# A change to a kernel

A Trainium2 kernel in Tile for eight cores. Each change is traced through the code before it is run; then its result is given, and at the end why.

## The inputs

From the reference program:

~~~python
kernel_name = 'mk_decoder_preln_d1_seqx_r8_3c7f6a'
~~~

The reference program's inputs, by name, type and shape, before any split over the cores:

~~~text
x: bfloat16 [64, 128, 128]
ctx_1024: bfloat16 [64, 77, 128]
L0_attn_Wq: bfloat16 [128, 128]
L0_attn_bq: bfloat16 [128]
L0_attn_Wk: bfloat16 [128, 128]
L0_attn_bk: bfloat16 [128]
L0_attn_Wv: bfloat16 [128, 128]
L0_attn_bv: bfloat16 [128]
L0_attn_Wo: bfloat16 [128, 128]
L0_attn_bo: bfloat16 [128]
L0_xattn_Wq: bfloat16 [16, 128, 8]
L0_xattn_bq: bfloat16 [16, 8]
L0_xattn_Wk: bfloat16 [16, 128, 8]
L0_xattn_bk: bfloat16 [16, 8]
L0_xattn_Wv: bfloat16 [16, 128, 8]
L0_xattn_bv: bfloat16 [16, 8]
L0_xattn_Wo: bfloat16 [128, 128]
L0_xattn_bo: bfloat16 [128]
L0_ffn_router_w: bfloat16 [128, 8]
L0_ffn_up_w: bfloat16 [7, 128, 512]
L0_ffn_gate_w: bfloat16 [7, 128, 512]
L0_ffn_down_w: bfloat16 [7, 512, 128]
L0_ffn_shared_up_w: bfloat16 [128, 512]
L0_ffn_shared_gate_w: bfloat16 [128, 512]
L0_ffn_shared_down_w: bfloat16 [512, 128]
~~~

## The kernel

This version passes the check below.

~~~python
import numpy as np
import ml_dtypes
import concourse.bass as bass
from concourse import mybir
from concourse.libnrt import get_dma_mask_from_physical, logical_to_physical_core_id, PhysicalAddress
BF = mybir.dt.bfloat16
F32 = mybir.dt.float32
I32 = mybir.dt.int32
U16 = mybir.dt.uint16
ACT = mybir.ActivationFunctionType
OP = mybir.AluOpType
AX = mybir.AxisListType
PSUM = bass.MemoryType.PSUM
ALL = ("core_a", "core_b", "hbm")
NB, S, D, H, DH, T = 8, 128, 128, 16, 8, 77
NE, HID = 8, 512
RW = 132
NOV = 7
SCALE = DH ** -0.5
SHIFT = 32.0
BOUND2 = ((74.0 + SHIFT) / SCALE) ** 2
def input_shard_spec():
    return {"x": (ALL, None, None), "ctx_1024": (ALL, None, None)}
def _consts():
    p = np.arange(128)
    d = p % 8
    ident = np.eye(128, dtype=np.float32)
    rot_t = np.zeros((128, 128), np.float32)
    for e in range(128):
        if e % 8 < 4:
            rot_t[e + 4, e] = -1.0
        else:
            rot_t[e - 4, e] = 1.0
    tri = np.triu(np.ones((128, 128), np.float32), 1)
    blk = (p[:, None] // 8 == p[None, :] // 8).astype(np.float32)
    cb = np.concatenate([ident, rot_t, tri, blk], 1).astype(ml_dtypes.bfloat16)
    inv = 1.0 / 10000.0 ** ((d % 4).astype(np.float32) / 4.0)
    ang = inv[:, None].astype(np.float32) * np.arange(128, dtype=np.float32)[None, :]
    hm = np.stack([(p % 32) // 8 == j for j in range(4)], 1).astype(np.float32)
    cf = np.concatenate([np.cos(ang), np.sin(ang), hm], 1).astype(np.float32)
    e8, s7 = np.arange(8.0), np.arange(7.0)
    rows = [1024 * e8, 8 - e8,
            np.tile(128 * (s7 + 1), (7, 1)).ravel(),
            (np.arange(7)[None, :] <= np.arange(6)[:, None]).ravel() * 1.0,
            np.repeat(s7, 6),
            128 * (1 + s7)]
    row = np.concatenate(rows)
    cr = np.concatenate([np.tile(row, (128, 1)), p[:, None] + 128.0 * e8[None, :]], 1).astype(np.float32)
    ci = np.tile(np.arange(1024, dtype=np.float16), (128, 1))
    return cb, cf, cr, ci
def kernel(tc, ins, outs):
    nc = tc.nc
    out = outs[0]
    cb_np, cf_np, cr_np, ci_np = _consts()
    NR = cr_np.shape[1]
    cb_d = nc.inline_tensor(cb_np, name="cst_b")
    cf_d = nc.inline_tensor(cf_np, name="cst_f")
    cr_d = nc.inline_tensor(cr_np, name="cst_r")
    ci_d = nc.inline_tensor(ci_np, name="cst_i")
    disp = nc.dram_tensor("disp", [NE * 1024, RW], U16)
    from contextlib import ExitStack
    with ExitStack() as es:
        cp = es.enter_context(tc.tile_pool(name="const", bufs=1))
        wk = es.enter_context(tc.tile_pool(name="work", bufs=2))
        x_sb = cp.tile([128, NB, D], BF, name="x_sb")
        xr = ins["x"][:, :, :].rearrange("b s d -> s b d")
        cb = cp.tile([128, 512], BF, name="cb")
        cf = cp.tile([128, 260], F32, name="cf")
        wq = cp.tile([128, 4, 128], BF, name="wq")
        brow = cp.tile([1, 8, 128], BF, name="brow")
        ctx_sb = cp.tile([T, NB, D], BF, name="ctx_sb")
        xw = cp.tile([128, 4, 128], BF, name="xw")
        rw = cp.tile([128, NE], BF, name="rw")
        upw = cp.tile([128, NE, HID], BF, name="upw")
        gtw = cp.tile([128, NE, HID], BF, name="gtw")
        dnw = cp.tile([128, NE, 4, D], BF, name="dnw")
        def row(eng, i, ap):
            eng.dma_start(brow[:, i], ap.rearrange("(o d) -> o d", o=1))
        crow = cp.tile([128, 2, 128], BF, name="crow")
        rrow = cp.tile([128, 4, 128], BF, name="rrow")
        nc.vector.memset(rrow[:], 0.0)
        ones256 = cp.tile([128, 256], BF, name="ones256")
        nc.vector.memset(ones256[:], 1.0)
        nc.vector.memset(crow[:], 0.0)
        nc.sync.dma_start(wq[:, 0], ins["L0_attn_Wq"][:, :])
        nc.scalar.dma_start(cb[:, 0:256], cb_d[:, 0:256])
        nc.sync.dma_start(x_sb[:, 0:2], xr[:, 0:2])
        nc.scalar.dma_start(wq[:, 1], ins["L0_attn_Wk"][:, :])
        nc.sync.dma_start(rrow[0:1, 2], ins["L0_attn_bq"][:].rearrange("(o d) -> o d", o=1))
        nc.scalar.dma_start(x_sb[:, 2:8], xr[:, 2:8])
        nc.sync.dma_start(rrow[0:1, 3], ins["L0_attn_bk"][:].rearrange("(o d) -> o d", o=1))
        nc.scalar.preload_act_table_set("natural_log_exp_and_others")
        nc.sync.dma_start(cf[:], cf_d[:, :])
        nc.sync.dma_start(cb[:, 256:512], cb_d[:, 256:512])
        nc.sync.dma_start(wq[:, 2], ins["L0_attn_Wv"][:, :])
        nc.sync.dma_start(wq[:, 3], ins["L0_attn_Wo"][:, :])
        nc.sync.dma_start(ctx_sb[:], ins["ctx_1024"][:, :, :].rearrange("b s d -> s b d"))
        row(nc.sync, 5, ins["L0_xattn_bk"][:, :].rearrange("h k -> (h k)"))
        row(nc.sync, 2, ins["L0_attn_bv"][:])
        nc.sync.dma_start(crow[1:2, 0], ins["L0_attn_bo"][:].rearrange("(o d) -> o d", o=1))
        for i, n in enumerate(["Wk", "Wv", "Wq"]):
            nc.gpsimd.dma_start(xw[:, (i + 1) % 3].rearrange("d (h k) -> d h k", h=H), ins["L0_xattn_" + n][:, :, :].rearrange("h d k -> d h k"))
        for i, n in ((4, "bq"), (6, "bv")):
            row(nc.sync, i, ins["L0_xattn_" + n][:, :].rearrange("h k -> (h k)"))
        nc.sync.dma_start(crow[1:2, 1], ins["L0_xattn_bo"][:].rearrange("(o d) -> o d", o=1))
        nc.sync.dma_start(xw[:, 3], ins["L0_xattn_Wo"][:, :])
        nc.sync.dma_start(rw[:], ins["L0_ffn_router_w"][:, :])
        cr = cp.tile([128, NR], F32, name="cr")
        nc.sync.dma_start(cr[:], cr_d[:, :])
        zz = cp.tile([128, 14 * RW], U16, name="zz")
        nc.gpsimd.memset(zz[:], 0)
        for i in range(4):
            nc.sync.dma_start(disp[i * 1792:(i + 1) * 1792, :].rearrange("(p j) c -> p (j c)", p=128), zz[:])
        nc.sync.dma_start(gtw[:, 7], ins["L0_ffn_shared_gate_w"][:, :])
        nc.sync.dma_start(upw[:, 7], ins["L0_ffn_shared_up_w"][:, :])
        nc.sync.dma_start(dnw[:, 7], ins["L0_ffn_shared_down_w"][:, :].rearrange("(c h) d -> h c d", h=128))
        nc.sync.dma_start(gtw[:, 0:7], ins["L0_ffn_gate_w"][:, :, :].rearrange("e d h -> d e h"))
        nc.sync.dma_start(upw[:, 0:7], ins["L0_ffn_up_w"][:, :, :].rearrange("e d h -> d e h"))
        for e in range(7):
            nc.sync.dma_start(dnw[:, e], ins["L0_ffn_down_w"][e, :, :].rearrange("(c h) d -> h c d", h=128))
        ci = cp.tile([128, 1024], mybir.dt.float16, name="ci")
        nc.sync.dma_start(ci[:], ci_d[:, :])
        ident, rot2, ones_r = cb[:, 0:128], cb[:, 0:256], ones256[:, 0:128]
        rot_t, tri = cb[:, 128:256], cb[:, 256:384]
        offs = np.cumsum([0, 8, 8, 49, 42, 42, 7, 8])
        c_reg, c_ramp, c_thr, c_le, c_s, c_row, c_tok = [cr[:, offs[i]:offs[i + 1]] for i in range(7)]
        csT, hm = cf[:, 0:256].rearrange("p (z s) -> p z s", z=2), cf[:, 256:260]
        blk = cb[:, 384:512]
        wT = cp.tile([128, 6, 128], BF, name="wT")
        bcol = cp.tile([128, 8], F32, name="bcol")
        bcb = cp.tile([128, 6], BF, name="bcb")
        x1 = cp.tile([128, NB, D], F32, name="x1")
        x2 = cp.tile([128, NB, D], F32, name="x2")
        yT = cp.tile([128, 3, NB * S], BF, name="yT")
        vm = cp.tile([128, NB, H, 9], BF, name="vm")
        kT = cp.tile([128, NB * S], BF, name="kT")
        qbd = cp.tile([128, 2, 4, NB * S], BF, name="qbd")
        ctxT = cp.tile([128, NB * T], BF, name="ctxT")
        kxT = cp.tile([128, NB * T], BF, name="kxT")
        vx = cp.tile([T, NB, H, 9], BF, name="vx")
        rls = cp.tile([128, 8, 2, H], F32, name="rls")
        warm = cp.tile([128, 128], BF, name="warm")
        nc.vector.memset(warm[:], 0.0)
        gb = cp.tile([128, 8], F32, name="gb")
        kxm = cp.tile([128, 1], F32, name="kxm")
        half = cp.tile([128, 2], F32, name="half")
        nc.gpsimd.memset(half[:], -0.5)
        eps = cp.tile([128, 1], F32, name="eps")
        nc.vector.memset(eps[:], 1e-5)
        nc.vector.memset(vm[:, :, :, 8:9], 1.0)
        nc.vector.memset(vx[:, :, :, 8:9], 1.0)
        stage = cp.tile([128, 8, NB * D], BF, name="stage")
        with tc.tile_pool(name="pt", bufs=1, space=PSUM) as pt, tc.tile_pool(name="spool", bufs=2, space=PSUM) as spool, \
                tc.tile_pool(name="opool", bufs=1, space=PSUM) as opool, tc.tile_pool(name="fpool", bufs=1, space=PSUM) as fpool, tc.tile_pool(name="ppool", bufs=8) as ppool, tc.tile_pool(name="hp", bufs=6) as hp:
            one11 = ones256[0:1, 0:1]
            def bias_cols(ps, lo, idx):
                for i, bi in enumerate(idx):
                    nc.tensor.matmul(ps[:, lo + i:lo + i + 1], brow[:, bi], one11, start=True, stop=True)
            def wprep_qk():
                wps = pt.tile([128, 512], F32, name="wps", tag="pa")
                nc.tensor.matmul(wps[:, 0:256], wq[:, 0], rot2, start=True, stop=True)
                nc.tensor.matmul(wps[:, 256:512], wq[:, 1], rot2, start=True, stop=True)
                fill(4)
                nc.scalar.copy(wT[:, 0:2].rearrange("p a b -> p (a b)"), wps[:, 0:256])
                nc.vector.tensor_copy(wT[:, 2:4].rearrange("p a b -> p (a b)"), wps[:, 256:512])
                b_ = rrow[0:1, 2:4].rearrange("p w (h z d) -> p (w h) z d", z=2, d=4)
                r_ = rrow[0:1, 0:2].rearrange("p w (h z d) -> p (w h) z d", z=2, d=4)
                nc.gpsimd.tensor_scalar(r_[:, :, 0], b_[:, :, 1], -1.0, 1.0, op0=OP.mult, op1=OP.mult)
                nc.gpsimd.tensor_copy(r_[:, :, 1], b_[:, :, 0])
            fpt = [fpool.tile([128, 512], F32, name="fp", tag="fp")]
            wtile = fpt[0][:, 384:512]
            def fill(n):
                for i in range(n):
                    nc.tensor.matmul(wtile, warm[:], warm[:], start=True, stop=True)
            def wprep_vo():
                wps = pt.tile([128, 512], F32, name="wps2", tag="pa")
                nc.tensor.matmul(wps[:, 0:128], wq[:, 2], ident, start=True, stop=True)
                nc.tensor.matmul(wps[:, 128:256], wq[:, 3], ident, start=True, stop=True)
                nc.scalar.copy(wT[:, 4:6].rearrange("p a b -> p (a b)"), wps[:, 0:256])
            def wprep_x1():
                bps = pt.tile([128, 512], F32, name="bps2", tag="pa")
                bias_cols(bps, 0, [4, 2, 6])
                late.append(lambda: nc.scalar.copy(bcol[:, 4:5], bps[:, 0:1]))
                late.append(lambda: nc.scalar.copy(bcb[:, 4:6], bps[:, 1:3]))
            def wprep_x2():
                bps = pt.tile([128, 512], F32, name="bps3", tag="pa")
                nc.tensor.matmul(bps[0:1, 0:128], bcb[:, 4:5], wT[:, 5], start=True, stop=True)
                nc.tensor.matmul(bps[0:1, 128:256], bcb[:, 5:6], xw[:, 3], start=True, stop=True)
                late.append(lambda: nc.scalar.copy(crow[0:1].rearrange("p a b -> p (a b)"), bps[0:1, 0:256]))
            def ln_stats(src, ps, fin=True):
                n = 2 * len(ps)
                mv = wk.tile([128, 6, 2], F32, name="mv", bufs=6)
                st = wk.tile([128, 6, 6], F32, name="st", bufs=4)
                for i in range(n):
                    nc.vector.bn_stats(st[:, i], src[:, 2 * ps[0] + i])
                for i in range(n):
                    nc.vector.bn_aggr(mv[:, i], st[:, i])
                rstd = wk.tile([128, 6], F32, name="rstd", bufs=6)
                if fin:
                    ln_rstd(mv, rstd, n)
                return mv, rstd
            def ln_parts(src, p):
                mv = wk.tile([128, 6, 2], F32, name="mv", bufs=6)
                st = wk.tile([128, 6, 6], F32, name="st", bufs=4)
                rstd = wk.tile([128, 6], F32, name="rstd", bufs=6)
                nc.vector.bn_stats(st[:, 0], src[:, 2 * p])
                return [lambda: nc.vector.bn_stats(st[:, 1], src[:, 2 * p + 1]), lambda: nc.vector.bn_aggr(mv[:, 0], st[:, 0]),
                        lambda: nc.vector.bn_aggr(mv[:, 1], st[:, 1])], (mv, rstd)
            def ln_rstd(mv, rstd, n=2):
                lv = wk.tile([128, 6], F32, name="lv", bufs=4)
                nc.scalar.activation(lv[:, 0:n], mv[:, 0:n, 1], ACT.Ln, bias=eps[:])
                nc.scalar.activation(rstd[:, 0:n], lv[:, 0:n], ACT.Exp, scale=-0.5)
            def ln_rstd_pool(mv, rstd):
                ve = wk.tile([128, 2], F32, name="ve", bufs=4)
                nc.gpsimd.tensor_scalar(ve[:], mv[:, 0:2, 1], 1e-5, 1.0, op0=OP.add, op1=OP.mult)
                nc.gpsimd.tensor_tensor(rstd[:, 0:2], ve[:], half[:], op=OP.pow)
            def ln_y(src, p, mv, rstd, o, eng, y=None):
                if y is None:
                    y = wk.tile([128, 2, D], BF, name="y", bufs=4)
                if eng == "pool":
                    nm = wk.tile([128, 2], F32, name="nm", bufs=4)
                    nc.gpsimd.tensor_scalar(nm[:], mv[:, o:o + 2, 0], -1.0, 1.0, op0=OP.mult, op1=OP.mult)
                for i in range(2):
                    if eng == "pool":
                        nc.gpsimd.tensor_scalar(y[:, i], src[:, 2 * p + i], nm[:, i:i + 1], rstd[:, o + i:o + i + 1], op0=OP.add, op1=OP.mult)
                    else:
                        nc.vector.tensor_scalar(y[:, i], src[:, 2 * p + i], mv[:, o + i, 0:1], rstd[:, o + i:o + i + 1], op0=OP.subtract, op1=OP.mult)
                return y
            def ln_tp(y, eng):
                tp = pt.tile([128, 512], BF, name="tp", tag="pa" if eng == "act" else "pd")
                for i in range(2):
                    nc.tensor.transpose(tp[:, i * 128:(i + 1) * 128], y[:, i, 0:D], ident)
                return tp
            late = []
            def flush():
                for f in late:
                    f()
                del late[:]
            def ln_t(y, p, ph, eng):
                tp = ln_tp(y, eng)
                dst = yT[:, ph, p * 256:(p + 1) * 256]
                if eng == "act":
                    late.append(lambda: nc.scalar.copy(dst, tp[:, 0:256]))
                else:
                    nc.vector.tensor_copy(dst, tp[:, 0:256])
            def masks(ph, p, qr, hv, npool=0):
                for j in range(4):
                    qo = qbd[:, ph, j, p * 256:(p + 1) * 256]
                    if j < npool:
                        nc.gpsimd.tensor_scalar(qo, qr[:], hv[:, j:j + 1], 1.0, op0=OP.mult, op1=OP.mult)
                    else:
                        nc.vector.tensor_scalar(qo, qr[:], hv[:, j:j + 1], None, op0=OP.mult)
            def square(sq, src, eng):
                eng.tensor_tensor(sq, src, src, op=OP.mult)
            def guard(ph, p, qr, sq, npool=0, between=()):
                n = 2 - ph
                np_ = pt.tile([128, n, 256], F32, name="n2", tag="pd")
                nc.tensor.matmul(np_[:].rearrange("p a q -> p (a q)"), blk, sq[:, 0:n].rearrange("p a q -> p (a q)"), start=True, stop=True)
                mq = wk.tile([128, 2], F32, name="mq", bufs=3)
                nc.vector.tensor_reduce(mq[:, 0:n], np_[:], axis=AX.X, op=OP.max)
                fs = list(between)
                if fs:
                    fs.pop(0)()
                g_ = gb[:, 4 * ph + p:4 * ph + p + 1]
                nc.vector.tensor_tensor(g_, mq[:, 0:1], kxm[:] if ph else mq[:, 1:2], op=OP.mult)
                if fs:
                    fs.pop(0)()
                hv = wk.tile([128, 4], F32, name="hv", bufs=3)
                nc.vector.scalar_tensor_tensor(hv[:], g_.to_broadcast([128, 4]), BOUND2, hm, op0=OP.is_le, op1=OP.mult)
                if fs:
                    fs.pop(0)()
                masks(ph, p, qr, hv, npool)
            def proj(p, w, tag="pd"):
                ps = slice(p * 256, (p + 1) * 256)
                qp = pt.tile([128, 2, 256], F32, name="qp", tag=tag)
                for z in range(2):
                    nc.tensor.matmul(qp[:, z], rrow[:, w if z else 2 + w], ones256[:], start=True, stop=False)
                    nc.tensor.matmul(qp[:, z], wT[:, 2 * w + z], yT[:, 0, ps], start=False, stop=True)
                return qp
            def rope(p, w, qp, dst):
                tt = wk.tile([128, 2, 256], BF, name="tt", bufs=4)
                nc.vector.tensor_tensor(tt[:].rearrange("p z (b s) -> p z b s", b=2), qp[:].rearrange("p z (b s) -> p z b s", b=2),
                                        csT.unsqueeze(2).to_broadcast([128, 2, 2, 128]), op=OP.mult)
                nc.vector.tensor_tensor(dst, tt[:, 0], tt[:, 1], op=OP.add)
            def query(p):
                return wk.tile([128, 256], BF, name="qr", bufs=4), wk.tile([128, 2, 256], BF, name="sq", bufs=4)
            def keys(p):
                return kT[:, p * 256:(p + 1) * 256]
            def prep_v(p):
                vp = pt.tile([128, 2, 128], F32, name="vp", tag="pa")
                for i in range(2):
                    nc.tensor.matmul(vp[:, i], yT[:, 0, (2 * p + i) * 128:(2 * p + i + 1) * 128], wT[:, 4], start=True, stop=True)
                late.append(lambda: nc.scalar.copy(vm[:, 2 * p:2 * p + 2, :, 0:8].rearrange("p b h d -> p (b h) d"), vp[:].rearrange("p b (h d) -> p (b h) d", h=H)))
            def xproj(p, qr):
                qp = pt.tile([128, 256], F32, name="xqp", tag="pd")
                nc.tensor.matmul(qp[:], xw[:, 0], yT[:, 1, p * 256:(p + 1) * 256], start=True, stop=True)
                nc.vector.tensor_scalar(qr[:], qp[:], bcol[:, 4:5], None, op0=OP.add)
            def ctx_s():
                prep["sqk"] = wk.tile([128, NB * T], BF, name="sqk", bufs=1)
                prep["mk"] = wk.tile([128, 2], F32, name="mk", bufs=1)
                square(prep["sqk"][:], kxT[:], nc.vector)
            def ctx_n(g):
                np_ = pt.tile([128, 512], F32, name="n2k", tag="pd")
                nc.tensor.matmul(np_[:, 0:4 * T], blk, prep["sqk"][:, g * 4 * T:(g + 1) * 4 * T], start=True, stop=True)
                mk = prep["mk"]
                nc.vector.tensor_reduce(mk[:, g:g + 1], np_[:, 0:4 * T], axis=AX.X, op=OP.max)
                if g == 1:
                    nc.vector.tensor_tensor(kxm[:], mk[:, 0:1], mk[:, 1:2], op=OP.max)
            def ctx_t():
                tp = pt.tile([128, 640], BF, name="ctp", tag="pa")
                for b in range(NB):
                    nc.tensor.transpose(tp[:, b * 80:b * 80 + T], ctx_sb[:, b], ident[0:T, 0:T])
                late.append(lambda: nc.scalar.copy(ctxT[:].rearrange("p (b t) -> p b t", b=8), tp[:].rearrange("p (b t) -> p b t", b=8)[:, :, 0:T]))
            def ctx_k(g):
                n4 = 4 * T
                kp = pt.tile([128, 512], F32, name="ckp", tag="pa")
                if g == 0:
                    bias_cols(kp, 400, [5])
                nc.tensor.matmul(kp[:, 0:n4], xw[:, 1], ctxT[:, g * n4:(g + 1) * n4], start=True, stop=True)
                if g == 0:
                    late.append(lambda: nc.scalar.copy(bcol[:, 5:6], kp[:, 400:401]))
                late.append(lambda: nc.scalar.activation(kxT[:, g * n4:(g + 1) * n4], kp[:, 0:n4], ACT.Identity, bias=bcol[:, 5:6]))
            def ctx_v(g):
                vp = pt.tile([128, 4, 128], F32, name="cvp", tag="pa")
                for b in range(4):
                    nc.tensor.matmul(vp[0:T, b], ctxT[:, (4 * g + b) * T:(4 * g + b + 1) * T], xw[:, 2], start=True, stop=True)
                late.append(lambda: nc.scalar.copy(vx[:, 4 * g:4 * g + 4, :, 0:8].rearrange("p b h d -> p (b h) d"), vp[0:T].rearrange("p b (h d) -> p (b h) d", h=H)))
            cfg = [(kT, vm, 128, x_sb, x1), (kxT, vx, T, x1, x2)]
            pbs, sps, fps = {}, {}, {}
            def score(t, k):
                ph, p = divmod(t, 4)
                kt, nk = cfg[ph][0], cfg[ph][2]
                b = 2 * p + k // 2
                sp = sps[t, k] = spool.tile([128, 2, 4, 128], F32, name="sp", tag="sp")
                for gg in range(2):
                    g = 2 * (k % 2) + gg
                    nc.tensor.matmul(sp[0:nk, gg], kt[32 * g:32 * g + 32, b * nk:(b + 1) * nk],
                                     qbd[32 * g:32 * g + 32, ph, :, b * 128:(b + 1) * 128], start=True, stop=True)
            def expo(t, k):
                ph, p = divmod(t, 4)
                nk = cfg[ph][2]
                if k % 2 == 0:
                    pbs[t, k // 2] = ppool.tile([128, H, 128], BF, name="pb")
                sp = sps.pop((t, k))
                pq = pbs[t, k // 2][0:nk, 8 * (k % 2):8 * (k % 2) + 8]
                nc.scalar.activation(pq.rearrange("p h q -> p (h q)"), sp[0:nk].rearrange("p a h q -> p (a h q)"), ACT.Exp, scale=SCALE, bias=-SHIFT)
                if ph == 0:
                    nc.gpsimd.affine_select(pq, pq, pattern=[[0, 8], [1, 128]], compare_op=OP.is_ge, fill=0.0, base=0, channel_multiplier=-1)
            def av(t, bi):
                ph, p = divmod(t, 4)
                vt, nk = cfg[ph][1:3]
                if bi == 0:
                    fps[t, 0] = opool.tile([128, 2, H, 9], F32, name="ol", tag="ol")
                pb = pbs.pop((t, bi))
                for h in range(H):
                    nc.tensor.matmul(fps[t, 0][:, bi, h], pb[0:nk, h], vt[:, 2 * p + bi, h], start=True, stop=True)
            def norm(t):
                ol = fps.pop((t, 0))
                rl = rls[:, t]
                nc.vector.reciprocal(rl, ol[:, :, :, 8])
                on = fps[t, 1] = wk.tile([128, 2, H, 8], BF, name="on", bufs=3)
                nc.vector.tensor_tensor(on[:], ol[:, :, :, 0:8], rl.unsqueeze(3).to_broadcast([128, 2, H, 8]), op=OP.mult)
            def otr(t, act=False):
                on = fps.pop((t, 1))
                fp = fps[t, 2] = fpt[0]
                tp = fp[:, 0:128].bitcast(BF)
                for bi in range(2):
                    nc.tensor.transpose(tp[:, bi * 128:(bi + 1) * 128], on[:, bi].rearrange("p h d -> p (h d)"), ident)
                oT = fps[t, 3] = wk.tile([128, 256], BF, name="oT", bufs=3)
                (nc.scalar.copy if act else nc.vector.tensor_copy)(oT[:], tp[:, 0:256])
            def wout(t):
                ph, p = divmod(t, 4)
                fp, oT = fps.pop((t, 2)), fps.pop((t, 3))
                wo = wT[:, 5] if ph == 0 else xw[:, 3]
                res, dst = cfg[ph][3:]
                yp = fp[:, 128:384].rearrange("p (b d) -> p b d", b=2)
                for bi in range(2):
                    nc.tensor.matmul(yp[:, bi], ones_r, crow[:, ph], start=True, stop=False)
                    nc.tensor.matmul(yp[:, bi], oT[:, bi * 128:(bi + 1) * 128], wo, start=False, stop=True)
                nc.vector.tensor_tensor(dst[:, 2 * p:2 * p + 2], yp, res[:, 2 * p:2 * p + 2], op=OP.add)
            oh = cp.tile([128, NB, NE], BF, name="oh")
            yext = []
            for p in range(4):
                ye_ = cp.tile([128, 2, RW], BF, name=f"yext{p}")
                yext.append(ye_)
            scat = []
            def router(p, tag="pd"):
                lp = pt.tile([128, 2, 2, NE], F32, name="lp", tag=tag)
                mx, m2, sm, pr = [wk.tile([128, 2], F32, name=n) for n in ("mx", "m2", "sm", "pr")]
                lm, ex, rr, ps = [wk.tile([128, 2, NE], F32, name=n) for n in ("lm", "ex", "rr", "ps")]
                sl = wk.tile([128, 2], I32, name="sl")
                ohp = oh[:, 2 * p:2 * p + 2]
                pos = lp[:, 1]
                wide = lambda v: v[:].unsqueeze(2).to_broadcast([128, 2, NE])
                def r0():
                    for i in range(2):
                        b = 2 * p + i
                        nc.tensor.matmul(lp[:, 0, i], yT[:, 2, b * 128:(b + 1) * 128], rw[:], start=True, stop=True)
                    nc.vector.tensor_reduce(mx[:], lp[:, 0], axis=AX.X, op=OP.max)
                def r1():
                    nc.vector.tensor_tensor(lm[:], lp[:, 0], wide(mx), op=OP.subtract)
                    nc.scalar.activation(ex[:], lm[:], ACT.Exp)
                def r2():
                    nc.vector.scalar_tensor_tensor(rr[:], lm[:], 0.0, c_ramp.unsqueeze(1).to_broadcast([128, 2, NE]), op0=OP.is_ge, op1=OP.mult)
                def r3():
                    nc.vector.tensor_reduce(m2[:], rr[:], axis=AX.X, op=OP.max)
                def r4():
                    nc.vector.tensor_tensor(ohp, rr[:], wide(m2), op=OP.is_equal)
                    nc.tensor.matmul(pos.rearrange("p i e -> p (i e)"), tri, ohp.rearrange("p i e -> p (i e)"), start=True, stop=False, skip_group_check=True)
                    for j in range(2 * p):
                        nc.tensor.matmul(pos, ones_r, oh[:, j:j + 1].to_broadcast([128, 2, NE]), start=False, stop=False, skip_group_check=True)
                    nc.tensor.matmul(pos[:, 1], ones_r, oh[:, 2 * p], start=False, stop=True, skip_group_check=True)
                def e3():
                    nc.vector.tensor_reduce(sm[:], ex[:], axis=AX.X, op=OP.add)
                def e4():
                    nc.vector.reciprocal(pr[:], sm[:])
                def e5():
                    nc.vector.tensor_single_scalar(yext[p][:].bitcast(F32)[:, :, 64], pr[:], 2.0, op=OP.mult)
                def p0():
                    nc.vector.tensor_tensor(ps[:], pos, c_reg.unsqueeze(1).to_broadcast([128, 2, NE]), op=OP.add)
                def p1():
                    nc.vector.tensor_tensor(ps[:], ps[:], ohp, op=OP.mult)
                def p2():
                    with nc.allow_low_precision("row indices below 8192 are exact"):
                        nc.vector.tensor_reduce(sl[:], ps[:], axis=AX.X, op=OP.add)
                def sc():
                    for i in range(2):
                        ins_ = nc.gpsimd.indirect_dma_start(out=disp[:, :], out_offset=bass.IndirectOffsetOnAxis(ap=sl[:, i:i + 1], axis=0),
                                                            in_=yext[p][:, i].bitcast(U16), in_offset=None)
                        for prev in scat:
                            tc.declare_no_dep(ins_.ins, prev.ins, reason="the rows of distinct tokens are distinct")
                        scat.append(ins_)
                return [r0, r1, r2, r3, r4, e3, p0, e4, p1, e5, p2, sc]
            def run(fs):
                for f in fs:
                    f()
            hs = {}
            def hidden_mm(g, c):
                gs = slice(g * 512, (g + 1) * 512)
                if (4 * g + c) % 3 == 2:
                    gp, up = [pt.tile([128, 512], F32, name="gu_" + t_, tag=t_) for t_ in ("pa", "pd")]
                else:
                    gu = spool.tile([128, 2, 512], F32, name="gu", tag="sp")
                    gp, up = gu[:, 0], gu[:, 1]
                nc.tensor.matmul(gp[:, 0:512], gtw[:, 7, c * 128:(c + 1) * 128], yT[:, 2, gs], start=True, stop=True)
                nc.tensor.matmul(up[:, 0:512], upw[:, 7, c * 128:(c + 1) * 128], yT[:, 2, gs], start=True, stop=True)
                sg = hp.tile([128, 512], BF, name="sg")
                nc.scalar.activation(sg[:], gp[:, 0:512], ACT.Silu)
                hs[g, c] = up, sg
            def hidden_hd(g, c):
                up, sg = hs[g, c]
                hd = hs[g, c] = hp.tile([128, 512], BF, name="hd", bufs=14)
                nc.vector.tensor_tensor(hd[:], up[:, 0:512], sg[:], op=OP.mult)
            def residual(q):
                xb = hs[q] = hp.tile([128, 2, 128], BF, name="xb", bufs=4)
                nc.gpsimd.tensor_copy(xb[:], x2[:, 2 * q:2 * q + 2])
            def down(g):
                a = hs["acc", g] = fpool.tile([128, 4, 128], F32, name="acc1", tag="fp") if g else opool.tile([128, 4, 128], F32, name="acc0", tag="ol")
                for i in range(4):
                    o = 256 * (i // 2) + i % 2
                    for c in range(4):
                        nc.tensor.matmul(a[:, i], hs[g, c][:, o:o + 255:2], dnw[:, 7, c], start=(c == 0 and i == 0), stop=False, skip_group_check=True)
                for q in (2 * g, 2 * g + 1):
                    for bi in range(2):
                        for j in range(2):
                            nc.tensor.matmul(a[64 * bi:64 * bi + 64, (q % 2) * 2 + j], ident[:, j:128:2], hs[q][:, bi], start=False, stop=False, skip_group_check=True)
            def check():
                rf = rls[:].rearrange("p t b h -> p (t b h)")
                ok = cp.tile([128, 264], BF, name="ok")
                okp = cp.tile([128, 1], BF, name="okp")
                def c0():
                    nc.vector.tensor_single_scalar(ok[:, 256:264], gb[:], BOUND2, op=OP.is_le)
                    nc.vector.tensor_single_scalar(ok[:, 0:256], rf, 1e-36, op=OP.is_ge)
                def c1():
                    nc.vector.scalar_tensor_tensor(ok[:, 0:256], rf, 1e30, ok[:, 0:256], op0=OP.is_le, op1=OP.mult)
                def c2():
                    nc.vector.tensor_reduce(okp[:], ok[:], axis=AX.X, op=OP.min)
                def c3():
                    okn = pt.tile([1, 1], F32, name="okn", tag="pd")
                    nc.tensor.matmul(okn[:], okp[:], ones256[:, 0:1], start=True, stop=True)
                    nc.vector.tensor_copy(flag[:], okn[:])
                return [c0, c1, c2, c3]
            flag = cp.tile([1, 1], I32, name="flag")
            def plan(between=(), tag="pd"):
                fs = list(between)
                def gap():
                    if fs:
                        fs.pop(0)()
                tot = pt.tile([128, NE], F32, name="tot", tag=tag)
                for i in range(NB):
                    nc.tensor.matmul(tot[:], ones_r, oh[:, i], start=(i == 0), stop=(i == NB - 1))
                sc = wk.tile([1, 8, 64], F32, name="sc", bufs=1)
                NT = sc[:, 1, 0:7]
                nc.vector.tensor_tensor(sc[:, 0, 0:49].rearrange("o (e k) -> o e k", k=7), tot[0:1, 0:7].unsqueeze(2).to_broadcast([1, 7, 7]),
                                        c_thr[0:1].rearrange("o (e k) -> o e k", k=7), op=OP.is_gt)
                gap()
                nc.vector.tensor_reduce(NT, sc[:, 0, 0:49].rearrange("o (e k) -> o e k", k=7), axis=AX.X, op=OP.add)
                gap()
                nc.vector.tensor_tensor(sc[:, 2, 0:42].rearrange("o (e f) -> o e f", f=7), NT.unsqueeze(1).to_broadcast([1, 6, 7]),
                                        c_le[0:1].rearrange("o (e f) -> o e f", f=7), op=OP.mult)
                nc.vector.tensor_reduce(sc[:, 3, 0:6], sc[:, 2, 0:42].rearrange("o (e f) -> o e f", f=7), axis=AX.X, op=OP.add)
                gap()
                ind = sc[:, 4, 0:42].rearrange("o (s e) -> o s e", e=6)
                nc.vector.tensor_tensor(ind, sc[:, 3, 0:6].unsqueeze(1).to_broadcast([1, 7, 6]), c_s[0:1].rearrange("o (s e) -> o s e", e=6), op=OP.is_le)
                nc.vector.tensor_reduce(sc[:, 5, 0:7], ind, axis=AX.X, op=OP.add)
                gap()
                nc.vector.tensor_tensor(sc[:, 6, 0:42].rearrange("o (s e) -> o s e", e=6), ind, NT[:, 0:6].unsqueeze(1).to_broadcast([1, 7, 6]), op=OP.mult)
                nc.vector.tensor_reduce(sc[:, 7, 0:7], sc[:, 6, 0:42].rearrange("o (s e) -> o s e", e=6), axis=AX.X, op=OP.add)
                gap()
                dyn = wk.tile([1, 2, 8], I32, name="dyn", bufs=1)
                nc.vector.tensor_single_scalar(dyn[:, 0, 0:7], sc[:, 5, 0:7], 512.0, op=OP.mult)
                nc.vector.scalar_tensor_tensor(sc[:, 7, 8:15], sc[:, 7, 0:7], -128.0, c_row[0:1], op0=OP.mult, op1=OP.add)
                nc.vector.scalar_tensor_tensor(dyn[:, 1, 0:7], sc[:, 5, 0:7], 1024.0, sc[:, 7, 8:15], op0=OP.mult, op1=OP.add)
                while fs:
                    gap()
                return dyn
            def slow_scores(t, bi):
                ph, p = divmod(t, 4)
                kt, nk = cfg[ph][0], cfg[ph][2]
                b = 2 * p + bi
                pb = pbs[t, bi] = ppool.tile([128, H, 128], BF, name="pb")
                for g in range(4):
                    sp = spool.tile([128, 2, 4, 128], F32, name="sp", tag="sp")
                    for j in range(4):
                        nc.tensor.matmul(sp[:, 0, j, 0:nk], qbd[32 * g:32 * g + 32, ph, j, b * 128:(b + 1) * 128],
                                         kt[32 * g:32 * g + 32, b * nk:(b + 1) * nk], start=True, stop=True)
                    ss = wk.tile([128, 4, 128], F32, name="ss")
                    nc.vector.tensor_copy(ss[:, :, 0:nk], sp[:, 0, :, 0:nk])
                    if ph == 0:
                        nc.gpsimd.affine_select(ss[:], ss[:], pattern=[[0, 4], [-1, 128]], compare_op=OP.is_ge, fill=-3.0e38, base=0, channel_multiplier=1)
                    smx = wk.tile([128, 4], F32, name="smx")
                    nc.vector.tensor_reduce(smx[:], ss[:, :, 0:nk], axis=AX.X, op=OP.max)
                    nc.vector.tensor_tensor(ss[:, :, 0:nk], ss[:, :, 0:nk], smx[:].unsqueeze(2).to_broadcast([128, 4, nk]), op=OP.subtract)
                    pn = wk.tile([128, 4, 128], BF, name="pn")
                    nc.scalar.activation(pn[:, :, 0:nk], ss[:, :, 0:nk], ACT.Exp, scale=SCALE)
                    tq = spool.tile([128, 2, 4, 128], F32, name="sp", tag="sp")
                    tb = tq[:, 0].rearrange("p a b -> p (a b)").bitcast(BF)
                    for j in range(4):
                        nc.tensor.transpose(tb[0:nk, j * 128:(j + 1) * 128], pn[:, j, 0:nk], ident)
                    nc.vector.tensor_copy(pb[0:nk, 4 * g:4 * g + 4].rearrange("p h q -> p (h q)"), tb[0:nk, 0:512])
            def slow():
                for i in range(4):
                    nc.sync.dma_start(disp[i * 1792:(i + 1) * 1792, :].rearrange("(p j) c -> p (j c)", p=128), zz[:])
                del scat[:]
                hs.clear()
                fpt[0] = fpool.tile([128, 512], F32, name="fp", tag="fp")
                for t in range(8):
                    ph, p = divmod(t, 4)
                    qr, _ = query(p)
                    if ph == 0:
                        rope(p, 0, proj(p, 0), qr[:])
                    else:
                        mv, rs = ln_stats(x1, [p])
                        ln_t(ln_y(x1, p, mv, rs, 0, "dve"), p, 1, "dve")
                        xproj(p, qr)
                    masks(ph, p, qr, hm)
                    for bi in range(2):
                        slow_scores(t, bi)
                        av(t, bi)
                    norm(t)
                    otr(t)
                    wout(t)
                for p in range(4):
                    mv, rs = ln_stats(x2, [p])
                    ln_y(x2, p, mv, rs, 0, "dve", yext[p][:, :, 0:D])
                    ln_t(yext[p], p, 2, "dve")
                    run(router(p))
            E_ = mybir.EngineType
            with tc.manual_schedule(engines={E_.PE, E_.Activation, E_.DVE, E_.Pool}):
                lnx, prep, ys = {}, {}, {}
                def prep_q(p, act=False):
                    qp = proj(p, 0)
                    prep[p] = qr, sq = query(p)
                    if act:
                        nc.scalar.square(sq[:, 0], qp[:, 0])
                    rope(p, 0, qp, qr[:])
                    if not act:
                        square(sq[:, 0], qr[:], nc.vector)
                def prep_k(p, act=False):
                    kp = proj(p, 1, "pa" if act else "pd")
                    if act:
                        nc.scalar.square(prep[p][1][:, 1], kp[:, 0])
                    rope(p, 1, kp, keys(p))
                    if not act:
                        square(prep[p][1][:, 1], keys(p), nc.vector)
                fill(26)
                mv0, rs0 = ln_stats(x_sb, [0])
                wprep_qk()
                y0 = ln_y(x_sb, 0, mv0, rs0, 0, "dve")
                ln_t(y0, 0, 0, "act")
                flush()
                mv3, rs3 = ln_stats(x_sb, [1, 2, 3])
                fill(4)
                prep_q(0, True)
                prep_k(0, True)
                for q in (1, 2, 3):
                    ys[q] = ln_y(x_sb, q, mv3, rs3, 2 * q - 2, "pool")
                guard(0, 0, *prep[0], 0)
                ln_t(ys.pop(1), 1, 0, "act")
                flush()
                wprep_vo()
                prep_q(1)
                prep_v(0)
                flush()
                score(0, 0)
                FILL = [2, 2, 2, 2, 0, 0, 0, 0]
                side = {(0, 0): lambda: ln_t(ys.pop(2), 2, 0, "act"), (0, 1): lambda: prep_v(1), (0, 2): lambda: ln_t(ys.pop(3), 3, 0, "act"),
                        (0, 3): wprep_x1, (1, 0): wprep_x2, (1, 1): ctx_t, (1, 2): lambda: ctx_k(0), (1, 3): lambda: ctx_k(1),
                        (2, 0): lambda: prep_v(2), (2, 2): lambda: ctx_v(0), (2, 3): lambda: ctx_v(1), (3, 0): lambda: prep_v(3)}
                prepare = {(0, 0): lambda: prep_k(1), (0, 1): lambda: guard(0, 1, *prep[1]), (0, 2): lambda: prep_q(2), (0, 3): lambda: prep_k(2),
                           (1, 0): lambda: guard(0, 2, *prep[2]), (1, 2): lambda: prep_q(3), (1, 3): lambda: prep_k(3), (2, 0): lambda: guard(0, 3, *prep[3]),
                           (2, 1): ctx_s, (2, 2): lambda: ctx_n(0), (2, 3): lambda: ctx_n(1)}
                def beat(t, k):
                    expo(t, k)
                    flush()
                    if (t, k) != (7, 3):
                        score(*divmod(4 * t + k + 1, 4))
                def extra(t, k):
                    for d in (side, prepare):
                        if (t, k) in d:
                            d[t, k]()
                for t in range(8):
                    beat(t, 0)
                    if 3 <= t < 7:
                        prep[t + 1] = qr, sq = query(t - 3)
                        xproj(t - 3, qr)
                        square(sq[:, 0], qr[:], nc.vector)
                    if t >= 2:
                        wout(t - 2)
                        src, q = (x1, t - 2) if t < 6 else (x2, t - 6)
                        if t < 3 or t == 7:
                            lnx[t - 2] = ln_stats(src, [q], False)
                        else:
                            between, lnx[t - 2] = ln_parts(src, q)
                    extra(t, 0)
                    beat(t, 1)
                    if 3 <= t < 7:
                        guard(1, t - 3, *prep[t + 1], between=between)
                    if t > 0:
                        av(t - 1, 0)
                    extra(t, 1)
                    if t == 7:
                        r0 = router(0)
                        run(r0[0:2])
                    fill(FILL[t])
                    beat(t, 2)
                    if t >= 2:
                        (ln_rstd if t < 5 or t == 7 else ln_rstd_pool)(*lnx[t - 2])
                        ys[t - 2] = ln_y(src, q, lnx[t - 2][0], lnx[t - 2][1], 0, "pool",
                                         yext[q][:, :, 0:D] if t >= 6 else None)
                    if t == 7:
                        run(r0[2:])
                    if t > 0:
                        av(t - 1, 1)
                        norm(t - 1)
                    extra(t, 2)
                    fill(FILL[t])
                    beat(t, 3)
                    if t > 0:
                        otr(t - 1)
                    if 2 <= t < 7:
                        ln_t(ys.pop(t - 2), q, 1 if t < 6 else 2, "dve")
                    extra(t, 3)
                    if t >= 4:
                        nc.gpsimd.memset(stage[:, 2 * t - 8:2 * t - 6].rearrange("p r f -> p (r f)").bitcast(F32), 0.0)
                    if t == 4:
                        for p in range(4):
                            nc.gpsimd.tensor_copy(yext[p][:].bitcast(F32)[:, :, 65:66], c_tok[:, 2 * p:2 * p + 2].unsqueeze(2))
                av(7, 0)
                av(7, 1)
                norm(7)
                ln_t(yext[1], 1, 2, "act")
                flush()
                wout(6)
                otr(7, True)
                l2 = ln_stats(x2, [2], False)
                r1 = router(1)
                run(r1[0:4])
                wout(7)
                ln_rstd(*l2)
                ln_y(x2, 2, *l2, 0, "pool", yext[2][:, :, 0:D])
                run(r1[4:7])
                l3 = ln_stats(x2, [3], False)
                run(r1[7:])
                ln_t(yext[2], 2, 2, "act")
                flush()
                ln_rstd(*l3)
                r2 = router(2)
                run(r2[0:2])
                ln_y(x2, 3, *l3, 0, "dve", yext[3][:, :, 0:D])
                run(r2[2:4])
                ln_t(yext[3], 3, 2, "act")
                flush()
                run(r2[4:7])
                r3 = router(3, "pa")
                run(r3[0:1])
                for a, b in zip(r2[7:], r3[1:]):
                    run([b, a])
                nc.scalar.preload_act_table_set("silu_and_others")
                fill(6)
                for c in (0, 1):
                    hidden_mm(0, c)
                run(r3[len(r2) - 6:])
                for q in range(4):
                    residual(q)
                order = [(g, c) for g in range(2) for c in range(4)]
                def piece(k):
                    if k + 2 < 8:
                        hidden_mm(*order[k + 2])
                    hidden_hd(*order[k])
                dyn = plan([lambda k=k: piece(k) for k in range(6)] + [lambda: (down(0), piece(6)), lambda: piece(7)])
            fin = cp.tile([128, NB, D], BF, name="fin")
            ye = cp.tile([128, 14, RW], U16, name="ye")
            yet = cp.tile([128, 14, 128], BF, name="yet")
            def experts(dyn, aside=()):
                aside = list(aside)
                nc.sync.dma_start(ye[:, 0:7], disp[0:7168, :].rearrange("(e r p) c -> r p e c", e=7, p=128)[0])
                ex_off = []
                for k, (eng, et) in enumerate([(nc.sync, mybir.EngineType.SP), (nc.scalar, mybir.EngineType.Activation)]):
                    lo, hi = [(0, 7), (7, 7)][k]
                    if lo == hi:
                        continue
                    _, rb = nc.values_load_multi_w_load_instructions(dyn[0:1, 1, lo:hi], engines=[et], min_val=0, max_val=7040)
                    for s_ in range(lo, hi):
                        eng.dma_start(ye[:, 7 + s_], disp[bass.ds(rb[s_ - lo], 128), :])
                gw, uw, dw = [w[:].rearrange(r) for w, r in ((gtw, "p e h -> p (e h)"), (upw, "p e h -> p (e h)"), (dnw, "p e c d -> p (e c d)"))]
                tiles = {}
                def slots(lo, hi):
                    tp = pt.tile([128, 512], BF, name="tpe", tag="pa")
                    for s_ in range(lo, hi):
                        nc.tensor.transpose(tp[:, (s_ - lo) * 128:(s_ - lo + 1) * 128], ye[:, s_].bitcast(BF)[:, 0:128], ident)
                    nc.scalar.copy(yet[:, lo:hi].rearrange("p s q -> p (s q)"), tp[:, 0:(hi - lo) * 128])
                def weights(s_):
                    if s_ < 7:
                        return lambda m, c: m[:, s_ * 512 + c * 128:s_ * 512 + (c + 1) * 128]
                    return lambda m, c: m[:, bass.ds(ex_off[s_ - 7] + c * 128, 128)]
                def tile_hidden(s_):
                    w = weights(s_)
                    pm = hp.tile([128, 1024], BF, name="pm", bufs=5)
                    nc.vector.tensor_scalar(pm[:], ci[:], ye[:, s_].bitcast(F32)[:, 65:66], None, op0=OP.is_equal)
                    gu = spool.tile([128, 2, 512], F32, name="gu", tag="sp")
                    for c in range(4):
                        nc.tensor.matmul(gu[:, 0, c * 128:(c + 1) * 128], w(gw, c), yet[:, s_], start=True, stop=True)
                    for c in range(4):
                        nc.tensor.matmul(gu[:, 1, c * 128:(c + 1) * 128], w(uw, c), yet[:, s_], start=True, stop=True)
                    sg = hp.tile([128, 512], BF, name="sg")
                    nc.scalar.activation(sg[:], gu[:, 0], ACT.Silu)
                    hd = hp.tile([128, 512], BF, name="hd", bufs=14)
                    nc.vector.tensor_tensor(hd[:], gu[:, 1], sg[:], op=OP.mult)
                    tiles[s_] = [w, pm, hd]
                def tile_down(s_):
                    w, pm, hd = tiles[s_]
                    rp = pt.tile([128, 512], F32, name="rp", tag=("pd", "pa")[s_ % 2])
                    for c in range(4):
                        nc.tensor.matmul(rp[:, 0:128], hd[:, c * 128:(c + 1) * 128], w(dw, c), start=(c == 0), stop=(c == 3))
                    rs_ = hp.tile([128, 128], BF, name="rs")
                    nc.scalar.activation(rs_[:], rp[:, 0:128], ACT.Copy, scale=ye[:, s_].bitcast(F32)[:, 64:65])
                    tiles[s_].append(rs_)
                def combine(s_):
                    _, pm, _, rs_ = tiles.pop(s_)
                    for i in range(NB):
                        o = 256 * (i // 2) + i % 2
                        nc.tensor.matmul(hs["acc", i // 4][:, i % 4], pm[:, o:o + 255:2], rs_[:], start=False, stop=(s_ == 13), skip_group_check=True)
                with tc.manual_schedule(engines={E_.PE, E_.Activation, E_.DVE, E_.Pool}):
                    for g in range(2):
                        for c in range(4):
                            if (g, c) not in hs:
                                hidden_mm(g, c)
                                hidden_hd(g, c)
                        for q in (2 * g, 2 * g + 1):
                            if q not in hs:
                                residual(q)
                    slots(0, 4)
                    slots(4, 7)
                    for g in range(2):
                        if ("acc", g) not in hs:
                            down(g)
                    for s_ in range(14 + 3):
                        if s_ < 14:
                            tile_hidden(s_)
                        if 0 <= s_ - 2 < 14:
                            tile_down(s_ - 2)
                        if s_ >= 7 and aside:
                            aside.pop(0)()
                        if s_ == 5:
                            ex_off.extend(nc.values_load_multi_w_load_instructions(dyn[0:1, 0, 0:7], engines=[mybir.EngineType.PE], min_val=0, max_val=6 * 512)[1])
                        if s_ in (4, 5):
                            slots(*((7, 11), (11, 14))[s_ - 4])
                        if s_ >= 3:
                            combine(s_ - 3)
                    for g in range(2):
                        nc.scalar.copy(fin[:, g * 4:(g + 1) * 4], hs["acc", g][:])
            experts(dyn, check())
            good = nc.values_load(flag[0:1, 0:1], min_val=0, max_val=128)
            with tc.If(good < 128, preferred_fallthrough_block=False):
                slow()
                dyn = plan()
                experts(dyn)
        ov = out[:, :, :].rearrange("(r b) s d -> r (b s d)", r=8).rearrange("r (a q f) -> q r a f", a=4, q=128)
        finv = fin[:].rearrange("p (a j) d -> p a (j d)", j=2)
        stv = stage[:].rearrange("p r (a f) -> p r a f", a=4)
        with tc.collective(replica_groups=[list(range(8))], shared_outs=[stage[:]], sems=2) as cc:
            for arm in tc.SwitchCoreId([E_.Pool, E_.SP, E_.Activation], n=128):
                rank = arm.logical % 8
                base = arm.logical - rank
                tgt = logical_to_physical_core_id(base, arm.node_id_4)
                if rank == 0:
                    nc.scalar.dma_start(ov[:, 0], finv)
                    tot = 0
                    for r in range(1, 8):
                        src = logical_to_physical_core_id(base + r, arm.node_id_4)
                        tot += bin(get_dma_mask_from_physical(src, tgt)).count("1")
                    cc.wait_entry_barrier(synchronizes=[stage[:]])
                    for g in range(2):
                        cc.wait_inc(cc.sems[g], tot, acquire=[stv[:, :, 2 * g:2 * g + 2]])
                        for a in (2 * g, 2 * g + 1):
                            (nc.sync, nc.scalar)[a % 2].dma_start(ov[:, 1:8, a], stv[:, 1:8, a])
                else:
                    ta = PhysicalAddress.from_phys(tgt)
                    for g in range(2):
                        cc.remote_dma(stv[:, rank, 2 * g:2 * g + 2], finv[:, 2 * g:2 * g + 2], remote_sem=cc.sems[g], pid=ta.pnc, routing_id=ta.rid,
                                      dma_engine_mask=get_dma_mask_from_physical(int(arm) % 128, tgt))
~~~

## The check

Each version is built for the chip and then run in the instruction-level simulator with its race detector on. The run must end, and the outputs must be finite and agree with the reference within bounds. A version can fail by a data race, a semaphore race, a deadlock, NaN or inf, wrong values, a read of memory that it has not written, or a refusal by the build. The simulator fills memory that was never written with NaN and refuses most reads of bytes that still belong to an earlier tile. Tile gives a tile its slot at its first write; tiles of one tag take their slots in the order in which the code first writes them, while other ready work may be reordered; a deadlock over slots is found when the kernel is built.

## Change 1, to the kernel above

~~~diff
--- before.py
+++ after.py
@@ -691,16 +691,16 @@
                 run(r2[2:4])
                 ln_t(yext[3], 3, 2, "act")
                 flush()
-                run(r2[4:7])
+                run(r2[4:6])
                 r3 = router(3, "pa")
                 run(r3[0:1])
-                for a, b in zip(r2[7:], r3[1:]):
-                    run([b, a])
+                run([r2[6], r3[1], r2[8], r2[9], r2[7], r2[10], r2[11]])
+                run(r3[2:6])
                 nc.scalar.preload_act_table_set("silu_and_others")
                 fill(6)
                 for c in (0, 1):
                     hidden_mm(0, c)
-                run(r3[len(r2) - 6:])
+                run(r3[6:])
                 for q in range(4):
                     residual(q)
                 order = [(g, c) for g in range(2) for c in range(4)]
@@ -708,13 +708,18 @@
                     if k + 2 < 8:
                         hidden_mm(*order[k + 2])
                     hidden_hd(*order[k])
-                dyn = plan([lambda k=k: piece(k) for k in range(6)] + [lambda: (down(0), piece(6)), lambda: piece(7)])
+                for k in range(8):
+                    piece(k)
+                    if k == 6:
+                        down(0)
+                dyn = plan()
             fin = cp.tile([128, NB, D], BF, name="fin")
             ye = cp.tile([128, 14, RW], U16, name="ye")
             yet = cp.tile([128, 14, 128], BF, name="yet")
             def experts(dyn, aside=()):
                 aside = list(aside)
-                nc.sync.dma_start(ye[:, 0:7], disp[0:7168, :].rearrange("(e r p) c -> r p e c", e=7, p=128)[0])
+                for lo, hi in ((0, 3), (3, 7)):
+                    nc.sync.dma_start(ye[:, lo:hi], disp[0:7168, :].rearrange("(e r p) c -> r p e c", e=7, p=128)[0, :, lo:hi])
                 ex_off = []
                 for k, (eng, et) in enumerate([(nc.sync, mybir.EngineType.SP), (nc.scalar, mybir.EngineType.Activation)]):
                     lo, hi = [(0, 7), (7, 7)][k]
@@ -770,14 +775,15 @@
                         for q in (2 * g, 2 * g + 1):
                             if q not in hs:
                                 residual(q)
-                    slots(0, 4)
-                    slots(4, 7)
-                    for g in range(2):
-                        if ("acc", g) not in hs:
-                            down(g)
+                    slots(0, 3)
+                    slots(3, 7)
                     for s_ in range(14 + 3):
                         if s_ < 14:
                             tile_hidden(s_)
+                        if s_ == 1:
+                            for g in range(2):
+                                if ("acc", g) not in hs:
+                                    down(g)
                         if 0 <= s_ - 2 < 14:
                             tile_down(s_ - 2)
                         if s_ >= 7 and aside:
~~~

### Trace

1. Hunks in order.
 - Hunk 1a: `run(r2[4:7])` becomes `run(r2[4:6])`. The zip loop becomes `run([r2[6], r3[1], r2[8], r2[9], r2[7], r2[10], r2[11]])` and `run(r3[2:6])`. It touches the router tiles `sm`, `pr`, `ps`, `sl`, `yext[2]`, `yext[3]` and the PSUM tiles `lp` (tags pd and pa).
 - Hunk 1b: `run(r3[len(r2) - 6:])` becomes `run(r3[6:])`.
 - Hunk 2a: the pieces run in a plain loop before `dyn = plan()`. `down(0)` comes after `piece(6)`. Tags pa, pd, sp, ol, sg and hd are involved.
 - Hunk 2b: the load of `ye[:, 0:7]` is split into 0..3 and 3..7.
 - Hunk 3: `slots(0, 3)` and `slots(3, 7)` replace 0..4 and 4..7, and the missing `down` calls move to trip `s_ == 1`.

2. Index table of the router list. `return [r0, r1, r2, r3, r4, e3, p0, e4, p1, e5, p2, sc]` gives 0 r0, 1 r1, 2 r2, 3 r3, 4 r4, 5 e3, 6 p0, 7 e4, 8 p1, 9 e5, 10 p2, 11 sc. The length is 12, so `len(r2) - 6` was 6 and `r3[6:]` is the same slice. Hunk 1b changes nothing.

3. Coverage for router 2. Earlier calls run 0..1 and 2..3. The new code runs 4, 5, then 6, 8, 9, 7, 10, 11. Every index appears once. For router 3, the calls are 0, then 1, then 2..5, then 6..11, also each once and in ascending order. No step is lost, but for router 2 the order is 8, 9, 7.

4. Is the order 9 before 7 harmless?
 - Index 9 is e5: `nc.vector.tensor_single_scalar(yext[p][:].bitcast(F32)[:, :, 64], pr[:], 2.0, op=OP.mult)`. It reads `pr`.
 - Index 7 is e4: `nc.vector.reciprocal(pr[:], sm[:])`. It is the only line in the router that writes `pr`.
 - For p = 2, the new list therefore emits the read of `pr` first and its only write afterwards. Both are on `nc.vector`, inside `manual_schedule` with DVE among the engines, so nothing in the code turns them round. Dependency tracking works in traced order: e4 would be a write after a read, which keeps e5 first.

5. Which bytes does that read meet? `pr` comes from `wk.tile([128, 2], F32, name=n)` in a pool of two buffers. Each `router(p)` call makes a new `pr` tile, for p = 0, 1, 2, 3. Router 0 writes the first and router 1 the second, each through its own e4 before its own e5. The third tile, router 2's, has no write before e5. A tile gets its slot at its first write, so at e5 this tile has no slot of its own with written contents. A slot recycled from router 0 would hold that tile's bytes, 1/sum for blocks 0 and 1. Either way the read is of memory that this tile has never written. No earlier line supplies the bytes under the name `pr`: `sm` is written by e3, but the reciprocal of it comes later.

6. Is the value consumed? Column 64 of `yext[2]` is scattered by sc, read back into `ye`, and used as `scale=ye[:, s_].bitcast(F32)[:, 64:65]` in `tile_down`. The read is live, and e5 is issued on every run of the main path.

7. The remaining order in hunk 1a. p0 (6) reads `pos` after r4 wrote it; p1 (8) reads `ps` after p0; p2 (10) reads `ps` after p1; sc (11) follows e5 and p2. For router 3, r1 reads `lp` and `mx` after r0; e3 reads `ex` after r1. Its r4 counts `oh[:, 0..5]` and `oh[:, 6]`, written by then. These close.

8. Hunk 2a, pieces. `order[k+2]` for k = 0..5 issues (0,2) .. (1,3), and `hidden_hd` for k = 0..7 follows each product by two trips. On (0,2) and (1,1), `(4*g+c) % 3 == 2` selects tags pa and pd. The router 3 `lp` (pa) has its last reader p0 before this, and the router 2 `lp` (pd) too. The tile `tot` (pd) is now written after the last `up` of tag pd is read by piece(5). `down(0)` at k = 6 needs `hs[0, 0..3]`, made at k = 0..3, and `xb` 0 and 1, made by `residual`. `acc0` (ol) follows `norm(7)`. The order is sound. `plan()` with no list only makes `gap` do nothing.

9. Hunk 2b. The view has shape r p e c; `[0, :, lo:hi]` gives 128 × 3 × 132 and 128 × 4 × 132, matching `ye[:, 0:3]` and `ye[:, 3:7]`. Together they cover slots 0..6 with no overlap.

10. Hunk 3. `slots(3, 7)` uses 4 × 128 = 512 columns of the `[128, 512]` tile, which fits exactly. `tile_hidden(0)` and `tile_hidden(1)` need `yet` 0 and 1, made by the first call. Does the moved `down` come before its accumulators are added to? `combine(0)` comes at `s_ == 3`, while `down(1)` comes at `s_ == 1`. The `hd` tiles live then number 8 + 2 = 10 of 14. In the slow arm both `down` calls run there with the same counts. This place holds.

11. Weighing. The hunks on pieces, loads, slots and `down` close. The order in step 4 does not: router 2's `pr` is read by e5 before e4 first writes it, on every schedule. The forecast is a refused read of memory that the tile has not written, met before any value is compared. Wrong values would be the fallback if stale bytes were let through.

Verdict before the run: it reads memory that it has not written, or goes out of bounds (chance of passing: 3 in 100).

### Result

The version read memory that it had not written, or went out of bounds.

~~~text
concourse.bass_interp.WorkerFailure: Worker process crashed during simulation: 1 (exit code 1), 2 (exit code 1), 3 (exit code 1), 4 (exit code 1), 5 (exit code 1), 6 (exit code 1), 7 (exit code 1), 8 (exit code 1)
Worker 1 raised RuntimeError: Attempt to read data for sbuf tensor pr_1333 (id: 201) accessed memory that's potentially conflicting with
- pr_1148 (line 389, id: 167)
(The other workers' errors are in this exception's `raised`, and on stderr.)
~~~

## Trying a fix

Steps 4 and 5 found this fault: `pr_1333` is router 2's `pr`, read by e5 before e4 writes it, and `pr_1148` is likely router 0's tile in the same slot of two. The repair must put `r2[7]` before `r2[9]`; the other routers already have that order.

~~~diff
--- before.py
+++ after.py
@@ -695,5 +695,5 @@
                 r3 = router(3, "pa")
                 run(r3[0:1])
-                run([r2[6], r3[1], r2[8], r2[9], r2[7], r2[10], r2[11]])
+                run([r2[6], r3[1], r2[7], r2[8], r2[9], r2[10], r2[11]])
                 run(r3[2:6])
                 nc.scalar.preload_act_table_set("silu_and_others")
~~~

Router 2 now runs `reciprocal` into `pr` before e5 reads it, and its list is ascending from 6 to 11, each index once. No tile, slot or semaphore is added. What remains is a second fault hidden behind the first: the split load, the later `down` calls or `plan()` after the pieces. Their counts close: two `sp` buffers, 10 of 14 `hd` tiles, and both `down` calls before the first `combine`. A pass is likely. Chance of passing: 93 in 100.

The patched version passed the check.

The run confirms that e4 before e5 for router 2 removes the refused read; it was simulated, not run on a chip. The patch cures the fault and gives up nothing of the change. The forecast's "10 of 14 `hd` tiles" fits the slow arm alone: on the main path `down(0)` has read its four, leaving 6. No run tested the split load, moved `down` or late `plan()` alone, and the pass does not show that the slow arm ran.

## Why change 1 failed

The deciding rule comes from the check's text: a tile gets its slot at its first write, and most reads of bytes still belonging to an earlier tile are refused, e5's read of `pr` among them. Before the change `zip(r2[7:], r3[1:])` took router 2's steps in ascending order, so e4 came ahead of e5.

A chip would be harmed too (not run): whatever bytes lie there would be doubled and scattered to `disp` by `sc`, and the later reciprocal arrives too late for the gate.

The trace in hindsight. The forecast was right. Steps 3 and 4 decided it, by putting the index table of step 2 against the new list and finding 9 ahead of 7; step 5 then found no earlier write under the name `pr`. One count is off: step 10's 8 + 2 = 10 live `hd` tiles holds for the slow arm alone. On the main path `down(0)` has already read its four, so 4 + 2 = 6 are still needed at `s_ == 1`; both fit in 14, and its conclusion stands. Step 1 also lists `yext[3]` among the tiles of hunk 1a, but that hunk runs router 3 only up to e3 (index 5), and e5 of router 3 runs in `r3[6:]`, so nothing turns on it. Step 5 left open whose bytes the read would meet; the message settles that they are potentially those of another `pr` tile, though not which router made it. Step 5's "recycled from router 0" was worded as a condition and fits two buffers. The pieces, split load and moved `down` that steps 8 to 10 closed remain in the patched version, so its run agrees with them in the simulator as far as it exercised them.

To carry over. When a list of deferred steps is re-sequenced by index, write out which tile each step reads and writes, and check that every tile's first write still comes before its first read in the new order.
